# A change to a kernel

A Trainium2 kernel in raw Bass. Each change is traced through the code before it is run; then its result is given, and at the end why.

## The inputs

The reference program's inputs, by name, type and shape:

~~~text
dense_ctx: float32 [1024, 16]
ids: int32 [1024, 32]
tbl_0: float32 [1000, 16]
tbl_1: float32 [1000, 16]
tbl_2: float32 [1000, 16]
tbl_3: float32 [1250, 16]
tbl_4: float32 [12500, 16]
tbl_5: float32 [125000, 16]
tbl_6: float32 [125000, 16]
tbl_7: float32 [1250, 16]
tbl_8: float32 [1000, 16]
tbl_9: float32 [1250, 16]
tbl_10: float32 [1250, 16]
tbl_11: float32 [125000, 16]
tbl_12: float32 [1000, 16]
tbl_13: float32 [1000, 16]
tbl_14: float32 [12500, 16]
tbl_15: float32 [125000, 16]
tbl_16: float32 [12500, 16]
tbl_17: float32 [125000, 16]
tbl_18: float32 [125000, 16]
tbl_19: float32 [12500, 16]
tbl_20: float32 [1250, 16]
tbl_21: float32 [1000, 16]
tbl_22: float32 [125000, 16]
tbl_23: float32 [1000, 16]
tbl_24: float32 [1000, 16]
tbl_25: float32 [12500, 16]
tbl_26: float32 [1250, 16]
tbl_27: float32 [1000, 16]
tbl_28: float32 [12500, 16]
tbl_29: float32 [1000, 16]
tbl_30: float32 [1000, 16]
tbl_31: float32 [1000, 16]
W_top1: float32 [208, 512]
b_top1: float32 [512]
W_top2: float32 [512, 256]
b_top2: float32 [256]
W_top3: float32 [256, 1]
L0_rec_W0: float32 [32, 32, 64]
L0_rec_W1: float32 [32, 64, 64]
L0_rec_W2: float32 [32, 64, 64]
~~~

## The kernel

This version passes the check below. Lines that stand in the diff are not repeated here, as marked.

~~~python
import concourse.bass as bass
from concourse import mybir
from contextlib import ExitStack
B, M, D, K = 1024, 32, 16, 64
P = 128
CHUNKS = B // P
COLS = D * P
HALF = COLS // 2
BLK = HALF // 2
TILES = M * K // P
STEPS = TILES // 2
DMA_STEPS = (0, 2, 4, 6)
EARLY_STEPS = tuple(s for s in DMA_STEPS if s < 6)
LATE_STEPS = tuple(s for s in DMA_STEPS if s >= 6)
PE_STEPS = tuple(s for s in range(STEPS) if s not in DMA_STEPS)
SHIFTS = 4
L1_TILES = M // 2 // SHIFTS + 1
L1_LAST = M // 2
SLOTS = 4
H1, H2 = 512, 256
# ... lines 21 to 26 stand in the diff
        s = PE_STEPS[j // 4]
        at = max([2 * s + 3] + [t + 1 for t in times[-1:]])
        assert at <= 16 + 2 * s - 2
        times.append(at)
    return times
TIMES = spread_times()
HEAD = sum(t < TILES for t in TIMES)
def head(q):
    return {TIMES[j]: [("spread", q, j)] for j in range(HEAD)}
def tail(q):
    return {TIMES[j] - TILES: [("spread", q, j)] for j in range(HEAD, SPREADS)}
def spread_at(j):
    return 2 * PE_STEPS[j // 4] + j % 4 // 2, j % 2
def with_next(at, extra):
    at = {k: list(v) for k, v in at.items()}
    for pos, job in extra:
        at.setdefault(pos, []).append(job)
    return at
AFTER = max([TIMES[j] - TILES for j in range(HEAD, SPREADS)], default=-1) + 1
PLAN = [tail(0),
        with_next(head(1), [(5, ("parts", 0)), (6, ("parts", 1)), (7, ("x0", 0)), (8, ("x0", 1))]),
        with_next(tail(1), [(AFTER, ("parts", 2)), (AFTER + 1, ("parts", 3)),
                            (AFTER + 2, ("x0", 2)), (AFTER + 3, ("x0", 3))]),
        head(0)]
PLAN_LAST = [tail(0), head(1), tail(1), {}]
def in_order(plan):
# ... lines 53 to 60 stand in the diff
    ALU = mybir.AluOpType
    ACT = mybir.ActivationFunctionType
    with ExitStack() as ctx:
        def sb(name, shape, dt=fp32):
            return ctx.enter_context(nc.sbuf_tensor(name, shape, dt))
        def ps(name, shape):
            return ctx.enter_context(nc.psum_tensor(name, shape, fp32))
        def sem(name):
            return ctx.enter_context(nc.semaphore(name))
        scratch = nc.dram_tensor("x0_scratch", (CHUNKS, 2 * M, COLS), fp32, kind="Internal").ap()
        ids_all = sb("ids_all", [P, CHUNKS + 1, M], i32)
        idx = sb("idx", [P, M], i32)
        rows = sb("rows", [P, M * D])
        rest = sb("rest", [P, M * D])
        parts = sb("parts", [P, 3, M * D], bf16)
        x0rep = sb("x0rep", [P, COLS])
        x0parts = sb("x0parts", [3 * M, COLS], bf16)
        x0shift = sb("x0shift", [P, L1_TILES, HALF])
        spread = sb("spread", [P, TILES, HALF])
        prod = sb("prod", [P, SLOTS, 2, HALF])
        prod1 = sb("prod1", [P, L1_TILES, HALF])
        w_1 = sb("w_1", [P, L1_TILES, K])
        w_1b = sb("w_1b", [P, L1_TILES, K])
# ... lines 84 to 90 stand in the diff
        last_sum = sb("last_sum", [P, P])
        z = sb("z", [P, 3, B])
        b_1 = sb("b_1", [P, H1 // P])
# ... lines 94 to 114 stand in the diff
        w23_in = sem("w23_in")
        small_in = sem("small_in")
# ... lines 117 to 123 stand in the diff
        w1_folded = sem("w1_folded")
        filled = sem("filled")
        emptied = sem("emptied")
# ... lines 127 to 132 stand in the diff
        prod_free = sem("prod_free")
        x1_ready = sem("x1_ready")
        x2_ready = sem("x2_ready")
        x2b_ready = sem("x2b_ready")
# ... lines 137 to 142 stand in the diff
        def job_no(c, job, jobs=JOBS):
            return len(JOBS_FIRST) + len(JOBS) * c + jobs.index(job)
        def spread_done(c, q, s, jobs):
            j = 4 * PE_STEPS.index(s) + 3
            if q == 1 or j >= HEAD:
                return 2 + job_no(c, ("spread", q, j), jobs) + 1
            if isinstance(c, int) and c == 0:
                return 2 + JOBS_FIRST.index(("spread", 0, j)) + 1
            return 2 + job_no(c - 1, ("spread", 0, j)) + 1
        def x0parts_done(c, i):
            if isinstance(c, int) and c == 0:
                return 2 + JOBS_FIRST.index(("parts", i)) + 1
            return 2 + job_no(c - 1, ("parts", i)) + 1
# ... lines 156 to 161 stand in the diff
            def held(semaphore, value):
                sp.wait_ge(semaphore, value)
                sp.sem_inc(passed, 1)
            sp.dma_start(ids_all[:, 0:CHUNKS, :], ids.rearrange("(c p) m -> p c m", p=P)).then_inc(ids_in, 16)
            sp.dma_start(identf, ident).then_inc(consts_in, 16)
            sp.dma_start(sel_f32.rearrange("p (t n) -> p t n", n=P),
                         select).then_inc(consts_in, 16)
            sp.dma_start(w_1[:, 0:4, :], w0a[:, 0:4, :]).then_inc(w1_in, 16)
            sp.dma_start(w_1[0:L1_LAST, 4, :], w0a[0:L1_LAST, 4, :]).then_inc(w1_in, 16)
            sp.wait_ge(w1_zeroed, 1)
            sp.dma_start(w_1b[M:P, 0, :], w0b[M:P, 0, :]).then_inc(w1_in, 16)
            sp.dma_start(w_1b[:, 1:4, :], w0b[:, 1:4, :]).then_inc(w1_in, 16)
            sp.dma_start(w_1b[0:L1_LAST, 4, :], w0b[0:L1_LAST, 4, :]).then_inc(w1_in, 16)
            for w_sb, w_dram in ((w_2, w1), (w_3, w2)):
                for a in range(2):
                    sp.dma_start(w_sb[K * a:K * a + K, :, :],
                                 w_dram.rearrange("(t a) h k -> a h t k", a=2)[a]).then_inc(w23_in, 16)
            sp.dma_start(b_1[:, :], bt1.rearrange("(t p) -> p t", p=P), allow_slow_non_contiguous=True).then_inc(small_in, 16)
            sp.dma_start(b_2[:, :], bt2.rearrange("(t p) -> p t", p=P), allow_slow_non_contiguous=True).then_inc(small_in, 16)
            sp.dma_start(w_top3[:, :], wt3.rearrange("(t p) o -> p (t o)", p=P), allow_slow_non_contiguous=True).then_inc(small_in, 16)
            def store_x0(c, q, done):
                held(emptied, done)
                sp.dma_start(scratch[c, :, q * HALF:(q + 1) * HALF],
# ... lines 185 to 191 stand in the diff
                    src = bass.AP(tensor=at.tensor, offset=at.offset,
                                  ap=[[COLS, M], [SHIFTS * COLS, 4], [1, HALF]])
                    sp.dma_start(x0shift[M * g:M * g + M, 0:4, :], src).then_inc(shift_in, 16)
                sp.dma_start(x0shift[0:L1_LAST, 4, :],
                             scratch[c, M // 2:M // 2 + L1_LAST, q * HALF:(q + 1) * HALF]).then_inc(shift_in, 16)
            def load_spread(c, q, steps, stage):
                held(scratch_in[q], 16 * (c + 1))
                for s in steps:
                    if stage is not None:
                        held(prod_ready, products_made(stage, s + (s == STEPS - 1)))
                    for a in range(2):
                        at = scratch[c, 4 * s + a, q * HALF:(q + 1) * HALF]
                        src = bass.AP(tensor=at.tensor, offset=at.offset,
# ... lines 205 to 220 stand in the diff
                load_spread(c, 1, EARLY_STEPS, 4 * c + 1)
                store_x0(c + 1, 0, 2 + job_no(c, ("x0", 1)) + 1)
                load_spread(c, 1, LATE_STEPS, 4 * c + 1)
                load_shifts(c + 1, 0, 2 * c + 2)
                store_x0(c + 1, 1, 2 + job_no(c, ("x0", 3)) + 1)
                load_shifts(c + 1, 1, 2 * c + 3)
                load_spread(c + 1, 0, DMA_STEPS, 4 * c + 3)
            load_spread(CHUNKS - 1, 1, DMA_STEPS, 4 * (CHUNKS - 1) + 1)
            sp.wait_ge(y_out, 2)
            sp.dma_start(out.rearrange("b o -> o b"), y[:, :]).then_inc(stored, 16)
            sp.wait_ge(stored, 16)
        @block.gpsimd
        def _(pool):
            def held(semaphore, value):
                pool.wait_ge(semaphore, value)
                pool.sem_inc(passed, 1)
            def set_idx(c):
                nc.gpsimd.tensor_copy(idx[:, :], ids_all[:, c, :]).then_inc(idx_set, 1)
            def gather(fields):
                for m in fields:
# ... lines 241 to 250 stand in the diff
                held(split, 4 * c + 2)
                nc.gpsimd.tensor_copy(parts[:, 1, :], rest[:, :]).then_inc(split, 1)
                pool.wait_ge(split, 4 * c + 3)
                nc.gpsimd.tensor_tensor(parts[:, 2, :], rest[:, :], parts[:, 1, :], ALU.subtract).then_inc(split, 1)
# ... lines 255 to 261 stand in the diff
                    nc.gpsimd.tensor_tensor(prod1[0:n, j, :], x0rep[0:n, q * HALF:(q + 1) * HALF],
                                            x0shift[0:n, j, :], ALU.mult).then_inc(prod1_ready, 1)
            def sum_d(c, q, layer, so_far):
                r = relu_out[layer]
                pair = 2 * c + q
                pool.wait_ge(summed, so_far)
                pool.wait_ge(relu_ready[layer], pair + (2 if layer == 2 else 1))
                nc.gpsimd.tensor_tensor(half_sum[:, :], r[:, 0:2 * P], r[:, 2 * P:4 * P],
                                        ALU.add).then_inc(relu_free[layer], 1)
                pool.wait_ge(relu_free[layer], pair + 2)
                to = pair_sum[:, layer, :] if q == 0 else last_sum[:, :]
                nc.gpsimd.tensor_tensor(to, half_sum[:, 0:P], half_sum[:, P:2 * P], ALU.add).then_inc(summed, 1)
                if q == 1:
# ... lines 275 to 304 stand in the diff
                if not last:
# ... lines 306 to 311 stand in the diff
                    sum_d(c + 1, 0, 0, sums + 6)
# ... lines 313 to 323 stand in the diff
            dve.wait_ge(consts_in, 32)
            nc.vector.tensor_copy(identb[:, :], identf).then_inc(cast_done, 1)
            nc.vector.tensor_copy(sel[:, :, :].rearrange("p t n -> p (t n)"), sel_f32).then_inc(cast_done, 1)
            dve.wait_ge(w1_in, 80)
            dve.wait_ge(w1_zeroed, 1)
            nc.vector.tensor_tensor(w_1[:, 0:4, :], w_1[:, 0:4, :], w_1b[:, 0:4, :], ALU.add).then_inc(w1_folded, 1)
            nc.vector.tensor_tensor(w_1[0:L1_LAST, 4, :], w_1[0:L1_LAST, 4, :], w_1b[0:L1_LAST, 4, :],
                                    ALU.add).then_inc(w1_folded, 1)
            dve.wait_ge(cast_done, 2)
            def products(n, s, x):
                dve.wait_ge(prod_free, n + 1)
                if s < STEPS - 1:
                    nc.vector.tensor_tensor(prod[:, s % SLOTS, :, :], spread[:, 2 * s:2 * s + 2, :],
                                            x[:, :].rearrange("p (a n) -> p a n", a=1).to_broadcast([P, 2, HALF]),
                                            ALU.mult).then_inc(prod_ready, 1)
                else:
# ... lines 340 to 350 stand in the diff
                    n = 4 * STEPS * c + 2 * STEPS * q
                    dve.wait_ge(x1_ready, 2 * c + q + 1)
                    for s in range(STEPS):
                        if s in DMA_STEPS:
                            dve.wait_ge(spread_in[s], 32 * (2 * c + q + 1))
                        else:
                            dve.wait_ge(emptied, spread_done(c, q, s, jobs))
                        products(n + s, s, x1)
                    dve.wait_ge(prod_free, SLOTS + n + STEPS)
                    for half in range(2):
                        nc.vector.tensor_scalar(x2[K * half:K * half + K, BLK:2 * BLK], acc[q][K:2 * K, :],
                                                0.0, None, ALU.max).then_inc(x2b_ready, 1)
                    dve.wait_ge(x2b_ready, 2 * (2 * c + q + 1))
                    dve.wait_ge(x2_ready, 2 * c + q + 1)
                    for s in range(STEPS):
                        products(n + STEPS + s, s, x2)
            with dve.Fori(0, CHUNKS - 1) as c:
                chunk(c, JOBS)
            chunk(CHUNKS - 1, JOBS_LAST)
        @block.scalar
        def _(act):
            act.sem_inc(emptied, 2)
            act.sem_inc(relu_ready[2], 1)
            def empty(n, bank, job):
                src = staged[bank % 2]
                act.wait_ge(filled, n + 1)
                if job[0] == "spread":
                    t, blk = spread_at(job[2])
                    nc.scalar.activation(spread[:, t, blk * BLK:(blk + 1) * BLK], src[:, :],
                                         ACT.Copy).then_inc(emptied, 1)
                elif job[0] == "x0":
                    i = job[1]
                    nc.scalar.activation(x0rep[:, i * QUART:(i + 1) * QUART], src[:, :],
                                         ACT.Copy).then_inc(emptied, 1)
                else:
                    i = job[1]
                    nc.scalar.activation(x0parts[:, i * QUART:(i + 1) * QUART],
                                         src[0:3 * M, 0:QUART // 2].bitcast(bf16), ACT.Copy).then_inc(emptied, 1)
            def twice(bank, to, ready, layer, pair):
                for blk in range(2 if layer == 0 else 1):
                    for half in range(2):
                        last = nc.scalar.activation(to[K * half:K * half + K, blk * BLK:(blk + 1) * BLK],
                                                    acc[bank][K * blk:K * blk + K, :], ACT.Relu)
                last.then_inc(ready, 1)
                if layer == 1:
                    act.wait_ge(x2b_ready, 2 * (pair + 1))
                once(bank, layer, pair)
            def once(bank, layer, pair):
                act.wait_ge(relu_free[layer], pair + 1)
                nc.scalar.activation(relu_out[layer][:, :], acc[bank][:, :], ACT.Relu).then_inc(relu_ready[layer], 1)
            def contracted(c, stage):
# ... lines 402 to 409 stand in the diff
                base, k = len(JOBS_FIRST) + len(JOBS) * c, 0
                def stage_jobs(at):
                    nonlocal k
                    for pos in sorted(at):
                        for job in at[pos]:
                            if job in (("x0", 0), ("x0", 2)):
                                q = job[1] // 2
                                act.wait_ge(prod1_ready, L1_TILES * (2 * c + q + 1))
                                act.wait_ge(scratch_in[q], 16 * (c + 1))
                            empty(base + k, len(JOBS_FIRST) + k, job)
                            k += 1
                stage_jobs(plan[0])
                contracted(c, 0)
                twice(0, x2, x2_ready, 1, 2 * c)
                contracted_1(2 * c + 1)
                twice(1, x1, x1_ready, 0, 2 * c + 1)
# ... lines 426 to 456 stand in the diff
            pe.sem_inc(prod_free, SLOTS)
# ... lines 458 to 464 stand in the diff
                if job[0] == "spread":
                    _, q, j = job
                    col = q * HALF + (j % 2) * BLK
# ... lines 468 to 474 stand in the diff
                        d = 4 * job[1] + i
                        src = parts[:, 0, d:d + 1]
                        three = bass.AP(tensor=src.tensor, offset=src.offset,
                                        ap=[list(src.ap[0]), [D, 3 * M]])
                        last = nc.tensor.transpose(to[0:3 * M, i * P // 2:(i + 1) * P // 2].bitcast(bf16), three,
                                                   identb[:, :])
                    last.then_inc(filled, 1)
            def contract(bank, w, moving, start, stop):
                for blk in range(2):
                    last = nc.tensor.matmul(acc[bank][K * blk:K * blk + K, :], w,
                                            moving[:, blk * BLK:(blk + 1) * BLK], start=start, stop=stop)
                return last
            def layer_1(c, q, bank):
                for j in range(L1_TILES):
                    n = P if j < L1_TILES - 1 else L1_LAST
                    pe.wait_ge(prod1_ready, L1_TILES * (2 * c + q) + j + 1)
                    contract(bank, w_1[0:n, j, :], prod1[0:n, j, :], j == 0,
                             j == L1_TILES - 1).then_inc(prod1_free, 1)
            def layer(c, stage, bank, w, at, base, k):
                for i in range(TILES):
                    if i % 2 == 0:
                        pe.wait_ge(prod_ready, products_made(stage, i // 2))
                    elif i == TILES - 1:
                        pe.wait_ge(prod_ready, products_made(stage, STEPS))
                    last = contract(bank, w[:, i, :], prod[:, i // 2 % SLOTS, i % 2, :], i == 0, i == TILES - 1)
                    if i % 2 == 1:
                        last.then_inc(prod_free, 1)
                    for job in at.get(i, ()):
                        job_matmuls(c + 1, base + k, len(JOBS_FIRST) + k, job)
                        k += 1
                return k
# ... lines 506 to 515 stand in the diff
                pe.wait_ge(relu_ready[0], 2 * c + 1)
                k = layer(c, stage, 0, w_2, plan[0], base, 0)
                pe.wait_ge(relu_ready[2], 2 * c + 1)
                layer_1(c, 1, 1)
                pe.wait_ge(relu_ready[1], 2 * c + 1)
                k = layer(c, stage + 1, 0, w_3, plan[1], base, k)
                pe.wait_ge(relu_ready[0], 2 * c + 2)
                k = layer(c, stage + 2, 1, w_2, plan[2], base, k)
                pe.wait_ge(relu_ready[2], 2 * c + 2)
                if not last:
# ... lines 526 to 562 stand in the diff
    from concourse.bass_utils import run_bass_kernel_spmd
    nc = bacc.Bacc("TRN2", target_bir_lowering=False, num_devices=1)
    arrays = {}
    def give(name, a):
        arrays[name] = np.ascontiguousarray(a)
        return nc.dram_tensor(name, arrays[name].shape, mybir.dt.from_np(arrays[name].dtype),
                              kind="ExternalInput").ap()
    w0 = np.asarray(inputs["L0_rec_W0"])
# ... lines 571 to 586 stand in the diff
            give("wt1", inputs["W_top1"]), give("bt1", inputs["b_top1"]),
            give("wt2", inputs["W_top2"]), give("bt2", inputs["b_top2"]),
            give("wt3", inputs["W_top3"])]
    out = nc.dram_tensor("y_out_dram", (B, 1), mybir.dt.float32, kind="ExternalOutput").ap()
    build(nc, *args, out)
    r = run_bass_kernel_spmd(nc, [arrays], core_ids=[0])
    return r.results[0]["y_out_dram"]
~~~

## The check

Each version is built for the chip and then run in the instruction-level simulator with its race detector on. The run must end, and the outputs must be finite and agree with the reference within bounds. A version can fail by a data race, a semaphore race, a deadlock, NaN or inf, wrong values, a read of memory that it has not written, or a refusal by the build. The simulator fills memory that was never written with NaN and refuses most reads of bytes that still belong to an earlier tile.

## Change 1, to the kernel above

~~~diff
--- before.py
+++ after.py
@@ -21,6 +21,9 @@
 QUART = COLS // 4
 SOON, NEXT = 14, 8
 SPREADS = 4 * len(PE_STEPS)
+SEL_X0 = 2 * len(PE_STEPS)
+SEL_SHIFT = SEL_X0 + 1
+SELECTS = SEL_SHIFT + L1_TILES
 def spread_times():
     times = []
     for j in range(SPREADS):
@@ -53,8 +56,10 @@
     return [job for at in plan for k in sorted(at) for job in at[k]]
 JOBS = in_order(PLAN)
 JOBS_LAST = in_order(PLAN_LAST)
-JOBS_FIRST = [("parts", i) for i in range(4)] + [("x0", i) for i in range(4)] + \
-             [("spread", 0, j) for j in range(HEAD)]
+JOBS_FIRST = [("parts", 0), ("parts", 1), ("x0", 0), ("x0", 1),
+              ("parts", 2), ("parts", 3), ("x0", 2), ("x0", 3)] + [("spread", 0, j) for j in range(HEAD)]
+SHIFT_AT = {4: [0, 1], 6: [2], 8: [3], 10: [4]}
+GROUPS = 4
 assert len(JOBS) % 2 == 0
 def build(nc, ids, tables, dense_t, ident, select, w0a, w0b, w1, w2, wt1, bt1, wt2, bt2, wt3, out):
     fp32, bf16, i32 = mybir.dt.float32, mybir.dt.bfloat16, mybir.dt.int32
@@ -84,7 +89,7 @@
         w_2 = sb("w_2", [P, TILES, K])
         w_3 = sb("w_3", [P, TILES, K])
         identb = sb("identb", [P, P], bf16)
-        sel = sb("sel", [3 * M, 2 * len(PE_STEPS) + 1, P], bf16)
+        sel = sb("sel", [3 * M, SELECTS, P], bf16)
         relu_out = [sb(f"relu_out{l}", [P, BLK]) for l in range(3)]
         half_sum = sb("half_sum", [P, 2 * P])
         pair_sum = sb("pair_sum", [P, 3, P])
@@ -94,21 +99,26 @@
         b_2 = sb("b_2", [P, H2 // P])
         w_top3 = sb("w_top3", [P, H2 // P])
         y = x0rep[0:1, 0:B]
-        w_top1 = sb("w_top1", [P, 3, H1])
-        w_topd = sb("w_topd", [D, H1])
+        top_in = sb("top_in", [P, 2, B])
+        w_top1 = sb("w_top1", [P, 2, H1])
         w_top2 = sb("w_top2", [P, H1 // P, H2])
-        dense = sb("dense", [D, B])
-        h_1 = [prod[:, 2 * i, :, :].rearrange("p a n -> p (a n)").rearrange("p (t n) -> p t n", n=BLK)
-               for i in range(2)]
-        h_2 = [prod[:, 2 * i + 1, 0, :].rearrange("p (t n) -> p t n", n=BLK) for i in range(2)]
-        SEL = 2 * len(PE_STEPS)
+        h_1, h_2 = [], []
+        for old in (x0shift, prod1):
+            tiles = old[:, :, :].rearrange("p j n -> p (j n)").rearrange("p (t n) -> p t n", n=BLK)
+            h_1.append(tiles[:, 0:H1 // P, :])
+            h_2.append(tiles[:, H1 // P:(H1 + H2) // P, :])
         flat = prod[:, :, :, :].rearrange("p s a n -> p (s a n)")
-        sel_f32 = flat[0:3 * M, 0:(SEL + 1) * P]
-        identf = flat[:, (SEL + 1) * P:(SEL + 2) * P]
+        sel_f32 = flat[0:3 * M, 0:SELECTS * P]
+        identf = flat[:, SELECTS * P:(SELECTS + 1) * P]
         acc = [ps(f"acc{i}", [P, BLK]) for i in range(2)]
         staged = [ps(f"staged{i}", [P, BLK]) for i in range(2)]
         x1 = ps("x1", [P, HALF])
         x2 = ps("x2", [P, HALF])
+        x1_a, x1_b, x2_a, x2_b = (x[:, i * BLK:(i + 1) * BLK] for x in (x1, x2) for i in range(2))
+        staged_0, staged_1 = staged[0][:, :], staged[1][:, :]
+        to_h1 = [(x1_a, x1_b, staged_0, staged_1), (x2_a, x2_b, staged_0, staged_1)]
+        to_h2 = [(acc[1][:, :], x1_a), (acc[0][:, :], x1_a)]
+        to_y = [x1_b, staged_0]
         ids_in = sem("ids_in")
         consts_in = sem("consts_in")
         w1_in = sem("w1_in")
@@ -117,7 +127,9 @@
         tower_in = sem("tower_in")
         ids_padded = sem("ids_padded")
         idx_set = sem("idx_set")
+        gathered_first = [sem(f"gathered_first{g}") for g in range(GROUPS)]
         gathered = sem("gathered")
+        split_first = sem("split_first")
         split = sem("split")
         cast_done = sem("cast_done")
         w1_zeroed = sem("w1_zeroed")
@@ -127,6 +139,7 @@
         scratch_in = [sem(f"scratch_in{i}") for i in range(2)]
         shift_in = sem("shift_in")
         spread_in = {s: sem(f"spread_in{s}") for s in DMA_STEPS}
+        shifted = sem("shifted")
         prod1_ready = sem("prod1_ready")
         prod1_free = sem("prod1_free")
         prod_ready = sem("prod_ready")
@@ -137,6 +150,8 @@
         relu_ready = [sem(f"relu_ready{l}") for l in range(3)]
         relu_free = [sem(f"relu_free{l}") for l in range(3)]
         summed = sem("summed")
+        swapped = sem("swapped")
+        folded = sem("folded")
         passed = sem("passed")
         h1_mm, h1_out, h2_mm, h2_out = sem("h1_mm"), sem("h1_out"), sem("h2_mm"), sem("h2_out")
         y_mm, y_out, stored = sem("y_mm"), sem("y_out"), sem("stored")
@@ -156,6 +171,7 @@
         def products_made(stage, i):
             return (STEPS + 1) * stage + i + 1
         FIRST_SUMS, SUMS = 1, 9
+        EARLY, LATE = slice(0, B - P), slice(B - P, B)
         block = ctx.enter_context(nc.Block())
         @block.sync
         def _(sp):
@@ -185,7 +201,7 @@
                              x0rep[0:2 * M, q * HALF:(q + 1) * HALF]).then_inc(scratch_in[q], 16)
             def load_shifts(c, q, pair):
                 held(scratch_in[q], 16 * (c + 1))
-                if not (isinstance(pair, int) and pair == 0):
+                if not (isinstance(pair, int) and pair == 1):
                     held(prod1_ready, L1_TILES * pair)
                 for g in range(SHIFTS):
                     at = scratch[c, g, q * HALF:(q + 1) * HALF]
@@ -205,16 +221,13 @@
                                       ap=[[0, K], [2 * COLS, 2], [1, HALF]])
                         sp.dma_start(spread[K * a:K * a + K, 2 * s:2 * s + 2, :], src).then_inc(spread_in[s], 16)
             def load_tower():
-                for a in range(2):
-                    sp.dma_start(w_top1[K * a:K * a + K, :, :],
-                                 wt1[0:3 * K, :].rearrange("(l p) n -> p l n", p=K)).then_inc(tower_in, 16)
-                sp.dma_start(w_topd[:, :], wt1[3 * K:3 * K + D, :]).then_inc(tower_in, 16)
+                sp.dma_start(w_top1[:, 0, :], wt1[0:P, :]).then_inc(tower_in, 16)
+                sp.dma_start(w_top1[0:K + D, 1, :], wt1[P:P + K + D, :]).then_inc(tower_in, 16)
                 sp.dma_start(w_top2[:, :, :], wt2.rearrange("(t p) n -> p t n", p=P)).then_inc(tower_in, 16)
-                sp.dma_start(dense[:, :], dense_t).then_inc(tower_in, 16)
-            store_x0(0, 0, 2 + 6)
-            load_shifts(0, 0, 0)
+                sp.dma_start(top_in[K:K + D, 1, :], dense_t).then_inc(tower_in, 16)
+            store_x0(0, 0, 2 + JOBS_FIRST.index(("x0", 1)) + 1)
             load_spread(0, 0, DMA_STEPS, None)
-            store_x0(0, 1, 2 + 8)
+            store_x0(0, 1, 2 + JOBS_FIRST.index(("x0", 3)) + 1)
             load_shifts(0, 1, 1)
             load_tower()
             with sp.Fori(0, CHUNKS - 1) as c:
@@ -241,10 +254,14 @@
                     nc.gpsimd.indirect_dma_start(
                         rows[:, m * D:(m + 1) * D], None, tables[m],
                         bass.IndirectOffsetOnAxis(ap=idx[:, m:m + 1], axis=0)).then_inc(gathered, 16)
-            def split_rows(c, parts_read=0, first=False):
+            def gather_first(g):
+                for m in range(g * M // GROUPS, (g + 1) * M // GROUPS):
+                    nc.gpsimd.indirect_dma_start(
+                        rows[:, m * D:(m + 1) * D], None, tables[m],
+                        bass.IndirectOffsetOnAxis(ap=ids_all[:, 0, m:m + 1], axis=0)).then_inc(gathered_first[g], 16)
+            def split_next(c, parts_read):
                 held(gathered, 16 * M * (c + 1))
-                if not first:
-                    held(filled, parts_read)
+                held(filled, parts_read)
                 nc.gpsimd.tensor_copy(parts[:, 0, :], rows[:, :]).then_inc(split, 1)
                 pool.wait_ge(split, 4 * c + 1)
                 nc.gpsimd.tensor_tensor(rest[:, :], rows[:, :], parts[:, 0, :], ALU.subtract).then_inc(split, 1)
@@ -255,7 +272,7 @@
             def layer_1(c, q, x0_done):
                 pair = 2 * c + q
                 pool.wait_ge(emptied, x0_done)
-                pool.wait_ge(shift_in, 16 * (SHIFTS + 1) * (pair + 1))
+                pool.wait_ge(shift_in, 16 * (SHIFTS + 1) * pair)
                 for j in range(L1_TILES):
                     n = P if j < L1_TILES - 1 else L1_LAST
                     pool.wait_ge(prod1_free, L1_TILES * pair + j + 1)
@@ -275,30 +292,38 @@
                     held(summed, so_far + 1)
                     nc.gpsimd.tensor_tensor(z[:, layer, bass.ts(c, P)], pair_sum[:, layer, :],
                                             last_sum[:, :], ALU.add).then_inc(summed, 1)
+            def fold(n, layer, cols, sums):
+                half = layer % 2
+                own = slice(K * half, K * half + K)
+                held(summed, sums)
+                if n:
+                    held(folded, n)
+                pool.wait_ge(swapped, n + 1)
+                nc.gpsimd.tensor_tensor(top_in[own, layer // 2, cols], top_in[own, layer // 2, cols],
+                                        z[own, layer, cols], ALU.add).then_inc(folded, 1)
             pool.sem_inc(relu_free[0], 1)
             pool.sem_inc(relu_free[1], 1)
             pool.sem_inc(relu_free[2], 1)
+            pool.wait_ge(ids_in, 16)
+            for g in range(GROUPS):
+                gather_first(g)
             nc.gpsimd.memset(ids_all[:, CHUNKS, :], 0).then_inc(ids_padded, 1)
-            pool.wait_ge(ids_padded, 1)
-            pool.wait_ge(ids_in, 16)
-            set_idx(0)
-            pool.wait_ge(idx_set, 1)
-            gather(range(M))
-            split_rows(0, first=True)
             set_idx(1)
-            pool.wait_ge(idx_set, 2)
-            pool.wait_ge(split, 4)
-            gather(range(SOON + NEXT))
-            layer_1(0, 1, 2 + 8)
-            gather(range(SOON + NEXT, M))
+            held(ids_padded, 1)
+            held(idx_set, 1)
+            for g in range(GROUPS):
+                pool.wait_ge(split_first, 4 * (g + 1))
+                gather(range(g * M // GROUPS, (g + 1) * M // GROUPS))
+            held(prod1_ready, L1_TILES)
+            layer_1(0, 1, 2 + JOBS_FIRST.index(("x0", 3)) + 1)
             sum_d(0, 0, 0, 0)
             def chunk(c, last):
                 sums = FIRST_SUMS + SUMS * c
                 if not last:
-                    split_rows(c + 1, parts_read=len(JOBS_FIRST) + len(JOBS) * c)
+                    split_next(c, parts_read=len(JOBS_FIRST) + len(JOBS) * c)
                     set_idx(c + 2)
-                    held(idx_set, c + 3)
-                    held(split, 4 * (c + 2))
+                    held(idx_set, c + 2)
+                    held(split, 4 * (c + 1))
                     gather(range(SOON))
                 sum_d(c, 0, 1, sums)
                 sum_d(c, 1, 0, sums + 1)
@@ -306,6 +331,10 @@
                     layer_1(c + 1, 0, 2 + job_no(c, ("x0", 1)) + 1)
                     gather(range(SOON, SOON + NEXT))
                 sum_d(c, 0, 2, sums + 3)
+                if last:
+                    for layer in range(3):
+                        fold(layer, layer, EARLY, sums + 4)
+                    held(folded, 3)
                 sum_d(c, 1, 1, sums + 4)
                 if not last:
                     layer_1(c + 1, 1, 2 + job_no(c, ("x0", 3)) + 1)
@@ -313,11 +342,15 @@
                     gather(range(SOON + NEXT, M))
                     sum_d(c, 1, 2, sums + 7)
                 else:
+                    fold(3, 0, LATE, sums + 6)
+                    fold(4, 1, LATE, sums + 6)
+                    held(folded, 5)
                     sum_d(c, 1, 2, sums + 6)
+                    fold(5, 2, LATE, sums + 8)
             with pool.Fori(0, CHUNKS - 1) as c:
                 chunk(c, False)
             chunk(CHUNKS - 1, True)
-            pool.wait_ge(gathered, 16 * M * (CHUNKS + 1))
+            pool.wait_ge(gathered, 16 * M * CHUNKS)
         @block.vector
         def _(dve):
             nc.vector.memset(w_1b[0:M, 0, :], 0.0).then_inc(w1_zeroed, 1)
@@ -340,11 +373,23 @@
                     for a in range(2):
                         nc.vector.tensor_tensor(prod[:, s % SLOTS, a, :], spread[:, 2 * s + a, :], x[:, :],
                                                 ALU.mult).then_inc(prod_ready, 1)
-            dve.wait_ge(emptied, 2 + 6)
-            dve.wait_ge(shift_in, 16 * (SHIFTS + 1))
+            for g in range(GROUPS):
+                cols = slice(g * M * D // GROUPS, (g + 1) * M * D // GROUPS)
+                dve.wait_ge(gathered_first[g], 16 * M // GROUPS)
+                nc.vector.tensor_copy(parts[:, 0, cols], rows[:, cols]).then_inc(split_first, 1)
+                dve.wait_ge(split_first, 4 * g + 1)
+                nc.vector.tensor_tensor(rest[:, cols], rows[:, cols], parts[:, 0, cols],
+                                        ALU.subtract).then_inc(split_first, 1)
+                dve.wait_ge(split_first, 4 * g + 2)
+                nc.vector.tensor_copy(parts[:, 1, cols], rest[:, cols]).then_inc(split_first, 1)
+                dve.wait_ge(split_first, 4 * g + 3)
+                nc.vector.tensor_tensor(parts[:, 2, cols], rest[:, cols], parts[:, 1, cols],
+                                        ALU.subtract).then_inc(split_first, 1)
+            dve.wait_ge(emptied, 2 + JOBS_FIRST.index(("x0", 1)) + 1)
             for j in range(L1_TILES):
                 n = P if j < L1_TILES - 1 else L1_LAST
-                nc.vector.tensor_tensor(prod1[0:n, j, :], x0rep[0:n, 0:HALF], x0shift[0:n, j, :],
+                dve.wait_ge(shifted, j + 1)
+                nc.vector.tensor_tensor(prod1[0:n, j, :], x0rep[0:n, 0:HALF], (x1, x2)[j % 2][0:n, :],
                                         ALU.mult).then_inc(prod1_ready, 1)
             def chunk(c, jobs):
                 for q in range(2):
@@ -402,8 +447,25 @@
                 act.wait_ge(prod_free, SLOTS + 4 * STEPS * c + STEPS * (stage + 1))
             def contracted_1(pair):
                 act.wait_ge(prod1_free, L1_TILES * (pair + 2))
+            def swap(layer, cols, sums):
+                half = layer % 2
+                act.wait_ge(summed, sums)
+                nc.scalar.activation(top_in[K * half:K * half + K, layer // 2, cols],
+                                     z[K * (1 - half):K * (1 - half) + K, layer, cols], ACT.Copy).then_inc(swapped, 1)
+            def hidden_1(i):
+                for t in range(H1 // P):
+                    act.wait_ge(h1_mm, H1 // P * i + t + 1)
+                    nc.scalar.activation(h_1[i][:, t, :], to_h1[i][t], ACT.Relu, bias=b_1[:, t:t + 1]).then_inc(h1_out, 1)
+            def hidden_2(i):
+                for t in range(H2 // P):
+                    act.wait_ge(h2_mm, H2 // P * i + t + 1)
+                    nc.scalar.activation(h_2[i][:, t, :], to_h2[i][t], ACT.Relu, bias=b_2[:, t:t + 1]).then_inc(h2_out, 1)
+            def result(i):
+                act.wait_ge(y_mm, i + 1)
+                nc.scalar.activation(y[:, i * BLK:(i + 1) * BLK], to_y[i][0:1, :], ACT.Copy).then_inc(y_out, 1)
             for n, job in enumerate(JOBS_FIRST):
                 empty(n, n, job)
+            act.wait_ge(small_in, 48)
             contracted_1(0)
             twice(1, x1, x1_ready, 0, 0)
             def chunk(c, plan, last):
@@ -426,31 +488,31 @@
                 stage_jobs(plan[1])
                 contracted(c, 1)
                 once(0, 2, 2 * c)
+                if last:
+                    for layer in range(3):
+                        swap(layer, EARLY, FIRST_SUMS + SUMS * (CHUNKS - 1))
                 stage_jobs(plan[2])
                 contracted(c, 2)
                 twice(1, x2, x2_ready, 1, 2 * c + 1)
                 if not last:
                     contracted_1(2 * c + 2)
                     twice(0, x1, x1_ready, 0, 2 * c + 2)
+                else:
+                    swap(0, LATE, FIRST_SUMS + SUMS * (CHUNKS - 1) + 3)
+                    swap(1, LATE, FIRST_SUMS + SUMS * (CHUNKS - 1) + 6)
+                    hidden_1(0)
                 stage_jobs(plan[3])
                 contracted(c, 3)
                 once(0 if last else 1, 2, 2 * c + 1)
             with act.Fori(0, CHUNKS - 1) as c:
                 chunk(c, PLAN, False)
             chunk(CHUNKS - 1, PLAN_LAST, True)
-            act.wait_ge(small_in, 48)
-            for i in range(2):
-                act.wait_ge(h1_mm, i + 1)
-                for t in range(H1 // P):
-                    last = nc.scalar.activation(h_1[i][:, t, :], (x1, x2)[t // 2][:, (t % 2) * BLK:(t % 2 + 1) * BLK],
-                                                ACT.Relu, bias=b_1[:, t:t + 1])
-                last.then_inc(h1_out, 1)
-                act.wait_ge(h2_mm, i + 1)
-                for t in range(H2 // P):
-                    last = nc.scalar.activation(h_2[i][:, t, :], acc[t][:, :], ACT.Relu, bias=b_2[:, t:t + 1])
-                last.then_inc(h2_out, 1)
-                act.wait_ge(y_mm, i + 1)
-                nc.scalar.activation(y[:, i * BLK:(i + 1) * BLK], staged[i][0:1, :], ACT.Copy).then_inc(y_out, 1)
+            swap(2, LATE, FIRST_SUMS + SUMS * CHUNKS - 1)
+            hidden_2(0)
+            hidden_1(1)
+            result(0)
+            hidden_2(1)
+            result(1)
         @block.tensor
         def _(pe):
             pe.sem_inc(prod1_free, L1_TILES)
@@ -458,7 +520,10 @@
             def job_matmuls(c, n, bank, job):
                 to = staged[bank % 2]
                 if job == ("parts", 0):
-                    pe.wait_ge(split, 4 * (c + 1))
+                    if isinstance(c, int) and c == 0:
+                        pe.wait_ge(split_first, 4 * GROUPS)
+                    else:
+                        pe.wait_ge(split, 4 * c)
                 if job[0] == "x0":
                     pe.wait_ge(emptied, x0parts_done(c, job[1]))
                 pe.wait_ge(emptied, n + 1)
@@ -468,7 +533,7 @@
                     nc.tensor.matmul(to[:, :], sel[:, j // 2, :], x0parts[:, col:col + BLK],
                                      start=True, stop=True).then_inc(filled, 1)
                 elif job[0] == "x0":
-                    nc.tensor.matmul(to[:, :], sel[:, SEL, :], x0parts[:, job[1] * QUART:(job[1] + 1) * QUART],
+                    nc.tensor.matmul(to[:, :], sel[:, SEL_X0, :], x0parts[:, job[1] * QUART:(job[1] + 1) * QUART],
                                      start=True, stop=True).then_inc(filled, 1)
                 else:
                     for i in range(4):
@@ -506,10 +571,40 @@
             pe.wait_ge(consts_in, 32)
             pe.wait_ge(cast_done, 2)
             for n, job in enumerate(JOBS_FIRST):
+                for j in SHIFT_AT.get(n, ()):
+                    if j >= 2:
+                        pe.wait_ge(prod1_ready, j - 1)
+                    rows_out = P if j < L1_TILES - 1 else L1_LAST
+                    for blk in range(2):
+                        last = nc.tensor.matmul((x1, x2)[j % 2][0:rows_out, blk * BLK:(blk + 1) * BLK],
+                                                sel[:, SEL_SHIFT + j, 0:rows_out],
+                                                x0parts[:, blk * BLK:(blk + 1) * BLK], start=True, stop=True)
+                    last.then_inc(shifted, 1)
                 job_matmuls(0, n, n, job)
             pe.wait_ge(w1_folded, 2)
             layer_1(0, 0, 1)
             pe.wait_ge(w23_in, 64)
+            def tower_1(i):
+                cols = slice(i * BLK, (i + 1) * BLK)
+                for t in range(H1 // P):
+                    nc.tensor.matmul(to_h1[i][t], w_top1[:, 0, t * P:(t + 1) * P], top_in[:, 0, cols],
+                                     start=True, stop=False)
+                    nc.tensor.matmul(to_h1[i][t], w_top1[0:K + D, 1, t * P:(t + 1) * P],
+                                     top_in[0:K + D, 1, cols], start=False, stop=True).then_inc(h1_mm, 1)
+            def tower_2(i):
+                for s in range(H1 // P):
+                    pe.wait_ge(h1_out, H1 // P * i + s + 1)
+                    for t in range(H2 // P):
+                        last = nc.tensor.matmul(to_h2[i][t], w_top2[:, s, t * P:(t + 1) * P], h_1[i][:, s, :],
+                                                start=s == 0, stop=s == H1 // P - 1)
+                        if s == H1 // P - 1:
+                            last.then_inc(h2_mm, 1)
+            def tower_3(i):
+                for s in range(H2 // P):
+                    pe.wait_ge(h2_out, H2 // P * i + s + 1)
+                    last = nc.tensor.matmul(to_y[i][0:1, :], w_top3[:, s:s + 1], h_2[i][:, s, :],
+                                            start=s == 0, stop=s == H2 // P - 1)
+                last.then_inc(y_mm, 1)
             def chunk(c, plan, last):
                 base = len(JOBS_FIRST) + len(JOBS) * c
                 stage = 4 * c
@@ -526,37 +621,22 @@
                     layer_1(c + 1, 0, 0)
                     pe.wait_ge(emptied, x0parts_done(c + 1, 3))
                     pe.wait_ge(relu_ready[1], 2 * c + 2)
+                else:
+                    pe.wait_ge(emptied, 2 + job_no(c, JOBS_LAST[-1], JOBS_LAST) + 1)
+                    pe.wait_ge(tower_in, 64)
+                    pe.wait_ge(folded, 3)
+                    tower_1(0)
                 layer(c, stage + 3, 0 if last else 1, w_3, plan[3], base, k)
             with pe.Fori(0, CHUNKS - 1) as c:
                 chunk(c, PLAN, False)
             chunk(CHUNKS - 1, PLAN_LAST, True)
-            pe.wait_ge(tower_in, 80)
             pe.wait_ge(small_in, 48)
-            pe.wait_ge(summed, FIRST_SUMS + SUMS * CHUNKS - 1)
-            for i in range(2):
-                if i:
-                    pe.wait_ge(h1_out, i)
-                cols = slice(i * BLK, (i + 1) * BLK)
-                for t in range(H1 // P):
-                    to = (x1, x2)[t // 2][:, (t % 2) * BLK:(t % 2 + 1) * BLK]
-                    for l in range(3):
-                        nc.tensor.matmul(to, w_top1[:, l, t * P:(t + 1) * P], z[:, l, cols],
-                                         start=l == 0, stop=False)
-                    last = nc.tensor.matmul(to, w_topd[:, t * P:(t + 1) * P], dense[:, cols], start=False, stop=True)
-                last.then_inc(h1_mm, 1)
-                pe.wait_ge(h1_out, i + 1)
-                if i:
-                    pe.wait_ge(h2_out, i)
-                for t in range(H2 // P):
-                    for s in range(H1 // P):
-                        last = nc.tensor.matmul(acc[t][:, :], w_top2[:, s, t * P:(t + 1) * P], h_1[i][:, s, :],
-                                                start=s == 0, stop=s == H1 // P - 1)
-                last.then_inc(h2_mm, 1)
-                pe.wait_ge(h2_out, i + 1)
-                for s in range(H2 // P):
-                    last = nc.tensor.matmul(staged[i][0:1, :], w_top3[:, s:s + 1], h_2[i][:, s, :],
-                                            start=s == 0, stop=s == H2 // P - 1)
-                last.then_inc(y_mm, 1)
+            tower_2(0)
+            pe.wait_ge(folded, 6)
+            tower_1(1)
+            tower_3(0)
+            tower_2(1)
+            tower_3(1)
 def kernel(**inputs):
     import numpy as np
     import concourse.bacc as bacc
@@ -571,16 +651,19 @@
     g, m, j = np.meshgrid(np.arange(SHIFTS), np.arange(M), np.arange(L1_TILES), indexing="ij")
     h = (m + SHIFTS * j + g) % M
     tiles = [2 * s + a for s in PE_STEPS for a in range(2)]
-    select = np.zeros((3, M, len(tiles) + 1, 2, K), np.float32)
+    select = np.zeros((3, M, SELECTS, 2, K), np.float32)
     for i, t in enumerate(tiles):
         for a in range(2):
             select[:, 2 * t + a, i, a, :] = 1.0
-    select[:, :, -1] = np.tile(np.eye(M, dtype=np.float32), (1, P // M)).reshape(M, 2, K)
+    eye = np.eye(M, dtype=np.float32)
+    select[:, :, SEL_X0] = np.tile(eye, (1, P // M)).reshape(M, 2, K)
+    for i in range(L1_TILES):
+        select[:, :, SEL_SHIFT + i] = eye[:, h[:, :, i].reshape(P)].reshape(M, 2, K)
     args = [give("ids", inputs["ids"]),
             [give(f"tbl_{i}", inputs[f"tbl_{i}"]) for i in range(M)],
             give("dense_t", np.asarray(inputs["dense_ctx"]).T),
             give("ident", np.eye(P, dtype=np.float32)),
-            give("select", select.reshape(3 * M, len(tiles) + 1, P)),
+            give("select", select.reshape(3 * M, SELECTS, P)),
             give("w0a", w0[m, h].reshape(P, L1_TILES, K)),
             give("w0b", w0[h, m].reshape(P, L1_TILES, K)),
             give("w1", inputs["L0_rec_W1"]), give("w2", inputs["L0_rec_W2"]),
~~~

### Trace

1. The hunks in order.
- Constants: `PE_STEPS` = (1,3,5,7), so `SEL_X0`=8, `SEL_SHIFT`=9, `SELECTS`=14.
- `JOBS_FIRST` reordered: parts0, parts1, x0 0, x0 1, parts2, parts3, x0 2, x0 3, then spreads. `SHIFT_AT`, `GROUPS`=4.
- `sel` grows. `top_in` is new, `w_top1` shrinks, `w_topd` and `dense` go. `h_1`/`h_2` alias `x0shift`, `prod1`. PSUM targets `to_h1`, `to_h2`, `to_y`.
- New semaphores `gathered_first`, `split_first`, `shifted`, `swapped`, `folded`.
- SP: `load_shifts(0,0)` removed, the skip moves to pair 1, four tower DMAs.
- Pool: `gather_first`, `split_next`, `shift_in` count, `fold`.
- DVE: first split, first products from `x1`/`x2`.
- ACT: `swap`, `hidden_1/2`, `result`. PE: shift matmuls, `tower_1..3`. Host `select`.

2. Space and shapes. SBUF per partition: `top_in` +8192 B, `sel` +1280 B, `w_top1` −2048, `w_topd` −2048, `dense` −4096; net +1280 B. The total is not added up here. PSUM is unchanged at 8 banks. `identf` ends at column 1920 of 8192. `x0shift` gives 10 tiles of 512, of which 6 are used.

3. Job counts. `TIMES` = 5,6,7,8,9,10,11,12,13,14,15,16,17,18,19,20; `HEAD`=11, `JOBS_FIRST` has 19 jobs. ("x0",1) has index 3, so the wait is `emptied`≥6; ("x0",3) has index 7, giving 10. The old values 8 and 10 belonged to the old order. `x0parts_done` uses `.index`, giving 3,4,7,8.

4. Prologue on Pool. `gathered_first[g]` reaches 16·8=128; DVE waits `16 * M // GROUPS`=128. The gather of chunk 1, group g, overwrites `rows` after `split_first`≥4(g+1), when DVE has read those columns. `gathered` totals 512 per chunk over the prologue plus seven chunks: 512·8 matches the final wait. `split_next(0)` waits 512, `split` runs 1..4, and PE's ("parts",0) for chunk 1 waits `split`≥4·1. `idx_set` is 1 after the prologue and c+2 after `set_idx(c+2)`. The row `ids_all[:,8]` is read at c=6, after `held(ids_padded,1)`. These counts agree.

5. Shift matmuls. At n=4, j=0 and j=1 write `x1`, `x2` from `x0parts[:,0:1024]`; job 3 had waited `emptied`≥4, covering parts0 and parts1. j=2 waits `prod1_ready`≥1, j=3 ≥2, j=4 ≥3: each is DVE's read of the same tensor two trips earlier. DVE needs `emptied`≥6 only, which job 3 supplies, so no cycle forms. Each DVE product has one PSUM input. j=4 writes 16 partitions and DVE reads 16. ACT's first `twice(1, x1, …)` follows `prod1_free`≥10, hence `prod1_ready`≥5.

6. `shift_in`. With pair 0 gone, pair p's load is the p-th: 80·p is right. The load for pair 1 has no earlier reader of `x0shift`. Pool's `held(prod1_ready, L1_TILES)` keeps its increments behind DVE's five. Closed by that line.

7. Sums in the last chunk. sums = 1+63 = 64. (0,1)→65, (1,0)→67, (0,2)→68, (1,1)→70, (1,2)→72. EARLY swaps wait 64, which covers chunk 6's last `z` write. LATE swaps wait 67, 70, 72, each after the q=1 write of that layer. `fold` waits 68, 70, 72 and `swapped`≥n+1; swap order is E0,E1,E2,L0,L1,L2, matching n=0..5. Does ACT block Pool? The EARLY swaps follow `once(0,2,14)`, which `sum_d(c,0,2)` needs; L1 follows `twice(1,x2…)`, which feeds `sum_d(c,1,1)`. No cycle. `swap` reads 64 partitions starting at 64 and writes at 0 for layers 0 and 2, and the reverse for layer 1, shifts `twice` also performs; both `fold` inputs start on the same partition.

8. Values. `top_in[:,0]` holds layers 0,1 folded, against `wt1[0:128]`; `top_in[0:80,1]` holds layer 2 and dense, against `wt1[128:208]`. The old form summed both halves against duplicated weights, which is the same sum. `tower_1(0)` reads columns 0:512, inside EARLY, after `folded`≥3 and `tower_in`≥64.

9. `tower_1(0)` writes `x1` and `staged`. The staged banks are covered by the `emptied` wait. `x1` was last read by DVE products of stage 30; `pe.wait_ge(relu_ready[2], 2 * c + 2)` does not cover that, but `layer` waited `prod_ready` for the last product of that stage. ACT's write of `x1` preceded those. `hidden_1(0)` writes `x0shift` tiles; Pool's last read (pair 15) is behind `contracted_1(15)`. Ordered.

10. `tower_2(0)` writes `acc[1]` and `x1_a`. `x1_a`: at s=0 it waits `h1_out`≥1, ACT's read of `x1_a`. `acc[1]`: readers are `twice(1,x2…)`/`once` on ACT and DVE's `tensor_scalar`. `layer(stage+3)` waited `prod_ready` on products that followed `x2b_ready` and `x2_ready`. The `once(1,1,15)` read increments `relu_ready[1]` to 16, which PE awaits only when not last. It reaches PE through Pool: `sum_d(c,1,1)` waits it, but `folded`≥6 comes only after `tower_2(0)`. At s=0 PE holds `h1_out`≥1, from a later ACT instruction. The Trainium skill's PSUM page calls ScalarE's queue strict FIFO; the same reliance appears in `last.then_inc`. A small residual risk stays here.

11. `tower_1(1)` writes `x2`, `staged`. `staged` reads by `hidden_1(0)` are covered by `h1_out`≥4 in `tower_2(0)`. `x2` readers are DVE's stage-31 products, waited by `layer`. `folded`≥6 covers LATE.

12. `tower_3(0)` writes `x1_b`, read at `h1_out`=2, long met. `h_2[0]` is read after `h2_out`≥1,2.

13. `tower_2(1)` writes `acc[0]` and `x1_a` after `h1_out`≥5. `acc[0]` was read by `once(0,2,15)`, awaited by `sum_d(c,1,2)`, before fold 5, so `folded`≥6 orders it. `x1_a` was read by `hidden_2(0)` t=1, and `tower_3(0)` waited `h2_out`≥2. Two groups interleave in different banks, so `start` flags do not clash.

14. `hidden_1(1)` writes `prod1` tiles 0..3; PE's last read of `prod1` is behind `contracted_1(15)`. `tower_3(1)` writes `staged_0`, read at `h1_out`=7; `tower_2(1)` waited 8. `result` writes `x0rep[0:1,0:1024]`, last read in earlier chunks; pair 15 reads the other half. `y_out` reaches 2.

15. Neighbours on the same engine. ACT: `swap` writes and `fold` overwrites after `swapped`. Bank pairs: while ACT reads `x1_b` in `hidden_1(0)`, PE writes other banks; `result(0)` reads `x1_b` while PE writes `x1_a`, a separate bank if `x1` starts on a bank edge. Pool: folds 0 and 2 share partitions but not bytes, and `held(folded, n)` sequences them. Pool's `half_sum` waits are unchanged. `act.wait_ge(small_in, 48)` now precedes all bias reads. PE's `parts` reads need `split_first`≥16, reached by a chain of waits; the last instruction of groups 0..2 is covered since 16 requires all increments. `held(filled, 19)` at c=0 protects `parts`; `rest` is protected through the `split_first` waits.

16. `folded` waits: 3 by PE, with `held(folded,3)` on Pool before fold 3; fold 4 holds 4; `held(folded,5)`. `swapped` waits follow single increments from one engine. `tower_in` is awaited only at its full 64. No ambiguous wait was found.

17. Weighing. No certain fault emerged. The riskiest new access is `tower_2(0)`'s write to `acc[1]` against `once(1,1,15)`, closed only by `pe.wait_ge(h1_out, …)` on a later ACT instruction; next come SBUF space and the 16-partition shift. The forecast is that the version passes, with a data race the likeliest alternative.

Verdict before the run: it passes the check (chance of passing: 66 in 100).

### Result

The version failed with a data race.

~~~text
RaceCondition: Serialization hazard (Pool instruction with Q7 core 4 reading SBUF partitions 64-79 then Pool instruction with Q7 core 0 reading SBUF partitions 64-79): the earlier instruction completes at semaphore $112 >= 4096 and engine Pool has only waited for $112 >= 3616 when the current instruction issues; two Q7 cores both reading, or both writing, the same 16 SBUF partitions at the same time can corrupt data and hang the Pool engine (seen on trn2 hardware). Make the Pool engine wait for the earlier instruction's completion before it issues the current one.
Earlier instruction:
I-828 :  PL DMACopy out=[dt.float32@rows_set+496:[[512, 128], [1, 16]]] in=[dt.float32@tbl_31_set:[[16, 1000], [1, 16]], dt.int32@idx_set+31:[[32, 128], [1, 1]], R[Pool_last_index_826]] queue=qPoolDynamic mode=Copy oob_is_err=True cce_op=AluOpType.bypass single_packet=False ant_dge_precooked=False  update:S[gathered]+=16
Current instruction:
I-876 :  PL TensorTensor wait:S[swapped]>=2 out=[dt.float32@top_in_set+131072:[[2048, 64], [1, 896]]] in=[dt.float32@top_in_set+131072:[[2048, 64], [1, 896]], dt.float32@z_set+197632:[[3072, 64], [1, 896]]] op=AluOpType.add  update:S[folded]++1
~~~

## Trying a fix

I-876 is the layer 1 `fold`: its operands start at partition 64, so Q7 core 0 reads partitions 64-79. I-828 is the gather of `tbl_31`, the last of the eight sets of 32; its index operand starts at partition 0, so core 4 reads 64-79. It completes at 16 * 32 * 8 = 4096. The last printed wait on `gathered` is `split_next`'s in trip 6, 3584; the message credits Pool with 3616, still short. The waits on `summed`, `folded` and `swapped` do not count gathers, and `pool.wait_ge(gathered, 16 * M * CHUNKS)` stands after the folds. The change set it off with `own = slice(K * half, K * half + K)` at `half` 1. The repair must wait for 4096 before the first fold, which covers fold 4 too and keeps the gathers overlapped with the sums before it.

~~~diff
--- before.py
+++ after.py
@@ -333,4 +333,5 @@
                 sum_d(c, 0, 2, sums + 3)
                 if last:
+                    held(gathered, 16 * M * CHUNKS)
                     for layer in range(3):
                         fold(layer, layer, EARLY, sums + 4)
~~~

At 4096 every gather has completed, so no gather's core 4 can still read partitions 64-79 when fold 1 or fold 4 issues. The neighbouring sums and folds are already separated by `held(summed, ...)` and `held(folded, ...)`. The gathers were all issued before the last chunk and need nothing from it, so no deadlock should form. The remaining risk is a second fault in the tower behind this one, such as the PSUM reuse by `tower_2(0)`. Chance of passing: 77 in 100.

The patched version passed the check.

The run confirms that the added wait clears the reported pair and that no second fault shows; the patched version was not run on a chip. It cures the fault. "The repair must wait for 4096 before the first fold" is too strong: fold 0 starts at partition 0, so the wait could stand before fold 1. The place chosen gives up any overlap of fold 0 with the last gathers. The old wait at Pool's end is now redundant.

## Why change 1 failed

The rule comes from the message: two Q7 cores must not both read, or both write, the same 16 partitions at once. The Trainium skill's GPSIMD Engine Reference says that consecutive Pool instructions are not a barrier between cores; the case it works out there is a read of partitions that a different core wrote. The kernel before the change had these gathers too, but its printed Pool instructions all start at partition 0. The message reports corruption and hangs on trn2; this kernel was not run on a chip.

The trace in hindsight. Step 15 stopped short: "Pool: folds 0 and 2 share partitions but not bytes, and `held(folded, n)` sequences them." It compared folds with folds only and did not ask which earlier Pool instructions were still in flight. Step 4 held the evidence, "512·8 matches the final wait", yet never asked where that wait stood. Step 7 noted "both `fold` inputs start on the same partition" without remarking that for layer 1 this is partition 64, new among Pool's printed instructions.

Step 17's riskiest access, `tower_2(0)` writing `acc[1]`, stands unchanged in the patched version and drew no report there. Steps 10 and 17 missed a cover for it: before `hidden_1(0)`, ACT's `swap(1, LATE, …)` waits `summed`≥70, which `sum_d(c, 1, 1)` reaches only after `relu_ready[1]`≥16, so the order does not rest on ACT's queue alone.

To carry over. When a change adds a Pool instruction or moves the start partition of one, count the Q7 cores from the start partition of each operand, and do the same for the neighbouring Pool instructions that can be in flight with it, indirect DMAs included. Where two different cores would both read, or both write, the same 16 partitions, check that Pool waits for the full completion of the earlier instruction before it issues the later one.
